# Inner-product feature interaction over embeddings, followed by a three-layer MLP

A Trainium2 kernel in raw Bass, and a series of changes to it. Each change is traced through the code, then its result is given.

The kernel handles 2048 rows in 8 steps of 256, each in two halves of 128. GpSimd fetches 21 fields by indirect DMA into `x`. The other 18 fields are looked up on TensorE by one-hot matmuls against tables split into three bf16 parts, which VectorE adds into `x`. Per half, TensorE transposes `x` in six units, ScalarE and VectorE split each unit into `xh` and `xl`, DMAs stack three copies into `xs`, and 16 projections are squared and summed into `z` for the MLP. Each engine but GpSimd follows its own sorted timetable, with the middle steps in a two-step loop, and counting semaphores order the engines and DMAs.

## The inputs

The reference program's inputs, by name, type and shape:

~~~text
dense_ctx: float32 [2048, 16]
ids: int32 [2048, 39]
tbl_0: float32 [125000, 64]
tbl_1: float32 [1250, 64]
tbl_2: float32 [1000, 64]
tbl_3: float32 [1000, 64]
tbl_4: float32 [1000, 64]
tbl_5: float32 [1000, 64]
tbl_6: float32 [1250, 64]
tbl_7: float32 [1250, 64]
tbl_8: float32 [1250, 64]
tbl_9: float32 [1000, 64]
tbl_10: float32 [1000, 64]
tbl_11: float32 [1250, 64]
tbl_12: float32 [1000, 64]
tbl_13: float32 [125000, 64]
tbl_14: float32 [12500, 64]
tbl_15: float32 [1250, 64]
tbl_16: float32 [1250, 64]
tbl_17: float32 [12500, 64]
tbl_18: float32 [125000, 64]
tbl_19: float32 [1000, 64]
tbl_20: float32 [1250, 64]
tbl_21: float32 [1000, 64]
tbl_22: float32 [12500, 64]
tbl_23: float32 [12500, 64]
tbl_24: float32 [1250, 64]
tbl_25: float32 [1250, 64]
tbl_26: float32 [1000, 64]
tbl_27: float32 [1250, 64]
tbl_28: float32 [1250, 64]
tbl_29: float32 [1250, 64]
tbl_30: float32 [1250, 64]
tbl_31: float32 [1250, 64]
tbl_32: float32 [12500, 64]
tbl_33: float32 [1250, 64]
tbl_34: float32 [1000, 64]
tbl_35: float32 [1250, 64]
tbl_36: float32 [1000, 64]
tbl_37: float32 [12500, 64]
tbl_38: float32 [12500, 64]
W_top1: float32 [144, 512]
b_top1: float32 [512]
W_top2: float32 [512, 256]
b_top2: float32 [256]
W_top3: float32 [256, 1]
L0_rec_inner_w: float32 [128, 39]
~~~

## The kernel

This version passes the check below.

~~~python
from contextlib import ExitStack
import concourse.bass as bass
import numpy as np
from concourse import mybir
F32 = mybir.dt.float32
BF16 = mybir.dt.bfloat16
F16 = mybir.dt.float16
F32R = mybir.dt.float32r
I32 = mybir.dt.int32
ALU = mybir.AluOpType
ACT = mybir.ActivationFunctionType
AX = mybir.AxisListType
P = 128
B, F, E, U = 2048, 39, 64, 128
D, H1, H2 = 16, 512, 256
TB = 128
NB = 2 * TB
STEPS = B // NB
KP = 125
WIDE = (slice(0, 112), slice(112, KP))
PAIR_CH = [8] * 6 + [10] * 3
PAIRS = len(PAIR_CH)
N_ONEHOT = 2 * PAIRS
PARTS = 3
GROUPS = [(0, 1), (2, 3), (4, 5), (6, 7), (8,)]
NG = len(GROUPS)
GROUP_OF = {k: g for g, pairs in enumerate(GROUPS) for k in pairs}
IDS_PARTS = (slice(0, 12), slice(12, N_ONEHOT))
IDS_LAST_GROUP = (2, NG - 1)
GATHERS = F - N_ONEHOT
J = 3
EG = 22
PITCH = J * EG
KT = J * F
UG = 4
UNITS = 6
WIDTH = [min(UG, EG - UG * u) for u in range(UNITS)]
ROWS_J = [J] * (UNITS - 1) + [2]
QUADS = 16
XS = 3
STACKED_BY = [3 * 16] * UNITS
STACKED_IN = [sum(STACKED_BY[k::XS]) for k in range(XS)]
SQUARES = QUADS // 2
SUMS = QUADS // 4
L = 2 * QUADS
START = -6.5
JOBS = [("look", (n // 2, n % 2), -3.9 + 1.5 * n) for n in range(2 * PAIRS)]
JOBS += [("mlp", part, at) for part, at in enumerate((22.3, 23, 23.8, 24.6))]
assert len(JOBS) % 2 == 0
UNIT_AT = [QUADS * h + 3 * u for h in range(2) for u in range(UNITS)]
TURN_AT = [at - 6 for at in UNIT_AT]
HIGH_LAG = 0.3
STACK_HIGH_LAG = 0.5
STACK_TOP_LAG = 0.9
LOW_LAG = 0.5
STACK_LOW_LAG = 0.8
JOB_LAG = 0.4
FILL_LAG = 0.6
READ_LAG = -0.2
HOT_AT = [(-9.5, -8.5), (-0.5, 0.7), (4, 5), (9.5, 10.5), (15.5, 16.5)]
IDS_AT = (6, 17.5)
LOOKS = 2 * PAIRS
MLP_READS = [2, 4, 6, 7]
MLPS = MLP_READS[-1]
def mlp_jobs(s):
    for n, (kind, part, at) in enumerate(JOBS):
        if kind == "mlp":
            yield n, at - 20 if isinstance(s, int) and s == STEPS - 1 else at
def timetable(rows, s):
    steps = [(at + k * L, k, name, n) for k in (-1, 0, 1) for at, name, n in rows(s + k)
             if START <= at + k * L < START + L]
    return [step[1:] for step in sorted(steps, key=lambda step: step[0])]
def build(nc, tables, ids, ids_by_field, ids16, dense_t, w_t, w1, b1, w2, b2, w3, out):
    with ExitStack() as ctx:
        def sb(name, shape, dt):
            return ctx.enter_context(nc.sbuf_tensor(name, shape, dt))
        def pb(name, shape, dt):
            return ctx.enter_context(nc.psum_tensor(name, shape, dt))
        def sem(name):
            return ctx.enter_context(nc.semaphore(name))
        x_all = sb("x_all", [P, 4, F * PITCH], F32)
        x = [x_all[:, k, :] for k in range(4)]
        x_slots = [t.rearrange("p (f c) -> p f c", c=PITCH) for t in x]
        sq_all = sb("sq_all", [P, 2, TB * 16], F32)
        sq = [sq_all[:, k, :].rearrange("p (b e) -> p b e", e=16) for k in range(2)]
        in_x = x_all[0:KP, 2:4, :].rearrange("p k c -> p (k c)")
        in_sq = sq_all[0:KP, :, :].rearrange("p k c -> p (k c)")
        STAGE = 2 * 10 * E
        homes = [in_x[:, k * STAGE:] for k in range(4)] + [in_sq[:, k * STAGE:] for k in range(3)]
        home_of = [0, 1, 2, 3, 4, 5, 6, 4, 5]
        stage = [homes[home_of[k]][:, 0:2 * ch * E].rearrange("p (q c e) -> p q c e", q=2, c=ch)
                 for k, ch in enumerate(PAIR_CH)]
        idx = [sb(f"idx{k}", [P, F], I32) for k in range(4)]
        idh = sb("idh", [KP, N_ONEHOT, NB], F16)
        onehot = [sb("onehot0", [KP, 8 * 4 * NB], BF16), sb("onehot1", [KP, 10 * 4 * NB], BF16)]
        hot_of = [onehot[g % 2][:, 0:PAIR_CH[pairs[0]] * 2 * len(pairs) * NB]
                  .rearrange("p (c q b) -> p c q b", c=PAIR_CH[pairs[0]], b=NB) for g, pairs in enumerate(GROUPS)]
        table = [sb(f"table{k}", [KP, 2, ch, PARTS, E], BF16) for k, ch in enumerate(PAIR_CH)]
        row_no = {ch: sb(f"row_no{ch}", [KP, ch], F32) for ch in sorted(set(PAIR_CH))}
        xh = [sb(f"xh{k}", [KT, TB * UG], F32R) for k in range(2)]
        xl = [sb(f"xl{k}", [KT, TB * UG], F32R) for k in range(2)]
        xs = [sb(f"xs{k}", [KT, J, TB * UG], F32R) for k in range(XS)]
        ws_f = sb("ws_f", [KT, U], F32)
        ws = sb("ws", [KT, U], F32R)
        ident = sb("ident", [P, P], F32)
        ones = sb("ones", [P, P], F32)
        zp = sb("zp", [P, TB, SUMS], F32)
        z = [sb(f"z{k}", [P, NB], F32) for k in range(2)]
        dense_f = sb("dense_f", [P, NB], F32)
        dense = sb("dense", [P, NB], F32R)
        y = sb("y", [1, NB], F32)
        w1z = sb("w1z", [P, H1], F32)
        w1d = sb("w1d", [P, H1], F32R)
        w2s = sb("w2s", [P, H1 // P, H2], F32)
        w3s = sb("w3s", [P, H2 // P], F32)
        b1s = sb("b1s", [P, H1 // P], F32)
        b2s = sb("b2s", [P, H2 // P], F32)
        h1 = sb("h1", [P, H1 // P, NB], F32)
        w1d_f = h1[:, 0:2, :].rearrange("p k c -> p (k c)")
        h2 = sb("h2", [P, H2 // P, NB], F32)
        ids_f = onehot[1][0:N_ONEHOT, 0:2 * B].bitcast(I32)
        ids_h = h1[0:N_ONEHOT, :, :].rearrange("p k c -> p (k c)").bitcast(F16)
        delta = [pb(f"delta{k}", [P, 2, TB, UG], F32) for k in range(2)]
        turned = [pb(f"turned{k}", [P, TB * UG], F32) for k in range(2)]
        side = [pb(f"side{k}", [P, 512], F32) for k in range(2)]
        idx_in = [sem(f"idx_in{k}") for k in range(4)]
        gathered = [sem(f"gathered{k}") for k in range(4)]
        ids_raw_in = sem("ids_raw_in")
        ids_half = sem("ids_half")
        ids16_out = sem("ids16_out")
        ids_in = [sem(f"ids_in{part}") for part in range(2)]
        tables_in = [sem(f"tables_in{k}") for k in range(PAIRS)]
        ws_in = sem("ws_in")
        w1d_in = sem("w1d_in")
        dense_in = sem("dense_in")
        rest_in = sem("rest_in")
        bias_in = sem("bias_in")
        stored = sem("stored")
        pads_zero = sem("pads_zero")
        ones_set = sem("ones_set")
        dense_zero = sem("dense_zero")
        w1d_zero = sem("w1d_zero")
        ident_set = sem("ident_set")
        rows_set = sem("rows_set")
        part1 = sem("part1")
        rest1 = sem("rest1")
        part2 = sem("part2")
        split = sem("split")
        hot = sem("hot")
        looked = sem("looked")
        filled = sem("filled")
        turned_up = sem("turned_up")
        xh_ready = sem("xh_ready")
        xl_ready = sem("xl_ready")
        stacked = [sem(f"stacked{k}") for k in range(XS)]
        dense_high = sem("dense_high")
        dense_low = sem("dense_low")
        w_high = sem("w_high")
        w_low = sem("w_low")
        projected = sem("projected")
        squared = sem("squared")
        summed = sem("summed")
        z_ready = sem("z_ready")
        mlp_done = sem("mlp_done")
        mlp_read = sem("mlp_read")
        out_row = out.rearrange("b o -> o b")
        at_units = lambda s: s * 2 * UNITS
        at_quads = lambda s: s * 2 * QUADS
        at_looks = lambda s: (s + 1) * LOOKS
        at_groups = lambda s: (s + 1) * NG
        at_mlps = lambda s: (s - 1) * 4
        at_reads = lambda s: (s - 1) * MLPS
        def in_range(s, first=0, last=STEPS - 1):
            return not isinstance(s, int) or first <= s <= last
        def wait(eng, semaphore, value):
            if not isinstance(value, int) or value > 0:
                eng.wait_ge(semaphore, value)
        def wait_stacked(eng, s, h, u):
            if u < 0:
                u += UNITS
                h -= 1
            if isinstance(s, int) and 2 * s + h < 0:
                return
            eng.wait_ge(stacked[u % XS], (s * 2 + h) * STACKED_IN[u % XS] + sum(STACKED_BY[u % XS:u + 1:XS]))
        def wait_projected(eng, s, h, u):
            if u < 0:
                u += UNITS
                h -= 1
            if isinstance(s, int) and 2 * s + h < 0:
                return
            eng.wait_ge(projected, at_quads(s) + QUADS * h + min(3 * u + 3, QUADS))
        def supersteps(eng, step, first, last):
            assert (last - first) % 2 == 1
            with eng.Fori(0, (last - first + 1) // 2) as i:
                for k in range(2):
                    step(i * 2 + (first + k), (first + k) % 2)
        with nc.Block() as block:
            @block.sync
            def _(sp):
                def load_idx(s, k):
                    sp.dma_start(idx[k][:, :], ids[bass.ds((s * 2 + k % 2) * TB, TB), :]).then_inc(idx_in[k], 16)
                def load_ids(s, part):
                    fields = IDS_PARTS[part]
                    src = ids16[bass.ds(s, 1), fields, :].rearrange("s f b -> (s f b)")
                    for rows in WIDE:
                        sp.dma_start(idh[rows, fields, :].rearrange("p f b -> p (f b)"),
                                     src.partition_broadcast(rows.stop - rows.start)).then_inc(ids_in[part], 16)
                def load_dense(s):
                    for i in range(4):
                        sp.dma_start(dense_f[32 * i:32 * i + D, :], dense_t[:, bass.ds((s - 1) * NB, NB)]).then_inc(dense_in, 16)
                def stack_high(s, h, u):
                    sp.wait_ge(xh_ready, at_units(s) + UNITS * h + u + 1)
                    sp.nop(nofuse=True)
                    wait_projected(sp, s, h, u - XS)
                    w = TB * WIDTH[u]
                    sp.dma_start(xs[u % XS][F:2 * F, :, 0:w].bitcast(F32),
                                 xh[u % 2][:, 0:w].bitcast(F32)).then_inc(stacked[u % XS], 16)
                def stack_low(s, h, u):
                    sp.wait_ge(xl_ready, at_units(s) + UNITS * h + u + 1)
                    w = TB * WIDTH[u]
                    sp.dma_start(xs[u % XS][2 * F:3 * F, :, 0:w].bitcast(F32),
                                 xl[u % 2][:, 0:w].bitcast(F32)).then_inc(stacked[u % XS], 16)
                load_idx(0, 0)
                load_idx(0, 1)
                for k, ch in enumerate(PAIR_CH):
                    if k >= 7:
                        sp.wait_ge(split, k - 3 + 1)
                    for q in range(2):
                        for rows in WIDE:
                            sp.dma_start(stage[k][rows, q, :, :], tables[2 * k + q].rearrange("(p c) e -> p c e", c=ch)[rows, :, :]).then_inc(tables_in[k], 16)
                    if k == 3:
                        for i in range(3):
                            sp.dma_start(ws_f[F * i:F * i + F, :], w_t).then_inc(ws_in, 16)
                load_idx(1, 2)
                load_idx(1, 3)
                sp.wait_ge(hot, 3)
                load_ids(1, 0)
                sp.wait_ge(w1d_zero, 1)
                for i in range(4):
                    sp.dma_start(w1d_f[32 * i:32 * i + D, :], w1[P:P + D, :]).then_inc(w1d_in, 16)
                sp.wait_ge(hot, NG)
                load_ids(1, 1)
                sp.dma_start(w1z[:, :], w1[0:P, :]).then_inc(rest_in, 16)
                sp.dma_start(w2s[:, :, :], w2.rearrange("(k p) n -> p k n", p=P)).then_inc(rest_in, 16)
                with nc.allow_non_contiguous_dma(reason="small vectors, once"):
                    sp.dma_start(w3s[:, :], w3.rearrange("(k p) o -> p (k o)", p=P)).then_inc(rest_in, 16)
                    sp.dma_start(b1s[:, :], b1.rearrange("(k p) -> p k", p=P)).then_inc(bias_in, 16)
                    sp.dma_start(b2s[:, :], b2.rearrange("(k p) -> p k", p=P)).then_inc(bias_in, 16)
                def rows(s):
                    todo = []
                    if in_range(s):
                        todo += [(at + STACK_HIGH_LAG, "stack high", U) for U, at in enumerate(TURN_AT)]
                        todo += [(at + STACK_LOW_LAG, "stack low", U) for U, at in enumerate(TURN_AT)]
                    if in_range(s, last=STEPS - 3):
                        todo += [(QUADS * h - 5, "idx", h) for h in range(2)]
                        todo += [(IDS_AT[part], "ids", part) for part in range(2)]
                    if in_range(s, first=1, last=STEPS):
                        todo += [(-6.4, "dense", 0)]
                    return todo
                def step(s, p):
                    for k, name, n in timetable(rows, s):
                        if name == "stack high":
                            stack_high(s + k, n // UNITS, n % UNITS)
                        elif name == "stack low":
                            stack_low(s + k, n // UNITS, n % UNITS)
                        elif name == "idx":
                            slot = 2 * ((p + k) % 2) + n
                            sp.wait_ge(gathered[slot], (s + k - (p + k) % 2 + 2) * (8 * GATHERS))
                            sp.nop(nofuse=True)
                            load_idx(s + k + 2, slot)
                        elif name == "ids":
                            sp.wait_ge(hot, at_groups(s + k) + IDS_LAST_GROUP[n] + 1)
                            sp.nop(nofuse=True)
                            load_ids(s + k + 2, n)
                        else:
                            wait(sp, dense_low, s + k - 1)
                            sp.nop(nofuse=True)
                            load_dense(s + k)
                sp.wait_ge(dense_zero, 1)
                step(0, 0)
                step(1, 1)
                supersteps(sp, step, 2, STEPS - 3)
                step(STEPS - 2, 0)
                step(STEPS - 1, 1)
                step(STEPS, 0)
                sp.wait_ge(stored, 16 * STEPS)
            @block.gpsimd
            def _(pool):
                def gather(s, p, first=False):
                    for h in range(2):
                        k = 2 * p + h
                        if not first:
                            pool.wait_ge(turned_up, at_units(s - 2) + UNITS * (h + 1))
                        pool.wait_ge(idx_in[k], 16 if first else s * 8 + (16 - 8 * p))
                        if not first:
                            pool.nop(nofuse=True)
                        for f in range(N_ONEHOT, F):
                            pool.indirect_dma_start(
                                x_slots[k][:, f, 0:E], None, tables[f],
                                bass.IndirectOffsetOnAxis(idx[k][:, f:f + 1], 0),
                            ).then_inc(gathered[k], 16)
                for ch, rows in row_no.items():
                    pool.iota(rows[:, :], [[1, ch]], base=0, channel_multiplier=ch,
                              allow_small_or_imprecise_dtypes=True).then_inc(rows_set, 1)
                pool.wait_ge(ones_set, 1)
                pool.affine_select(ident[:, :], ones[:, :], [[-1, P]], ALU.is_equal, 0.0,
                                   base=0, channel_multiplier=1).then_inc(ident_set, 1)
                gather(0, 0, first=True)
                pool.wait_ge(split, 4)
                pool.wait_ge(ids16_out, 16)
                gather(1, 1, first=True)
                supersteps(pool, gather, 2, STEPS - 1)
            @block.tensor
            def _(pe):
                def free_bank(s, n):
                    known = isinstance(s, int)
                    for back in range(3):
                        for m in reversed(range(n if back == 0 else len(JOBS))):
                            kind, what = JOBS[m][:2]
                            there = not known or (s - back >= 1 if kind == "mlp" else -1 <= s - back < STEPS - 1)
                            if m % 2 == n % 2 and there:
                                if kind == "look":
                                    pe.wait_ge(filled, at_looks(s - back) + 2 * what[0] + what[1] + 1)
                                else:
                                    pe.wait_ge(mlp_read, at_reads(s - back) + MLP_READS[what])
                                return
                def look_up(s, n, k, h):
                    free_bank(s, n)
                    g = GROUP_OF[k]
                    if h == 0:
                        pe.wait_ge(hot, at_groups(s) + g + 1)
                    if isinstance(s, int) and s == -1 and h == 0:
                        pe.wait_ge(split, k + 1)
                    for q in range(2):
                        for c in range(PAIR_CH[k]):
                            mm = pe.matmul(side[n % 2][:, q * PARTS * E:(q + 1) * PARTS * E],
                                           hot_of[g][:, c, 2 * (k - GROUPS[g][0]) + q, h * TB:(h + 1) * TB],
                                           table[k][:, q, c, :, :].rearrange("p r e -> p (r e)"),
                                           start=c == 0, stop=c == PAIR_CH[k] - 1)
                    mm.then_inc(looked, 1)
                def mlp(s, n, part, p):
                    if part == 0:
                        pe.wait_ge(z_ready, 2 * s)
                        pe.wait_ge(dense_low, s)
                    free_bank(s, n)
                    bank = side[n % 2]
                    if part < 2:
                        for m in range(2):
                            cols = slice((2 * part + m) * P, (2 * part + m + 1) * P)
                            o = bank[:, m * NB:(m + 1) * NB]
                            pe.matmul(o, w1z[:, cols], z[1 - p][:, :], start=True, stop=False)
                            mm = pe.matmul(o, w1d[:, cols], dense[:, :], start=False, stop=True)
                    elif part == 2:
                        for m in range(2):
                            for k in range(H1 // P):
                                if m == 0:
                                    pe.wait_ge(mlp_read, at_reads(s) + k + 1)
                                mm = pe.matmul(bank[:, m * NB:(m + 1) * NB], w2s[:, k, m * P:(m + 1) * P],
                                               h1[:, k, :], start=k == 0, stop=k == H1 // P - 1)
                    else:
                        for k in range(H2 // P):
                            pe.wait_ge(mlp_read, at_reads(s) + MLP_READS[1] + k + 1)
                            mm = pe.matmul(bank[0:1, 0:NB], w3s[:, k:k + 1], h2[:, k, :],
                                           start=k == 0, stop=k == H2 // P - 1)
                    mm.then_inc(mlp_done, 1)
                def transpose(s, h, u, p):
                    k = 2 * p + h
                    if u == 0:
                        pe.wait_ge(gathered[k], (s - p + 2) * (8 * GATHERS))
                        pe.wait_ge(filled, at_looks(s) + h - 1)
                    wait(pe, xl_ready, at_units(s) + UNITS * h + u - 1)
                    o = turned[u % 2][0:KT, 0:TB * WIDTH[u]].rearrange("p (b g) -> p b g", g=WIDTH[u])
                    for g in range(WIDTH[u]):
                        e0 = UG * u + g
                        mm = pe.transpose(o[:, :, g], x[k][:, e0:e0 + EG * (KT - 1) + 1:EG], ident[:, :])
                    mm.then_inc(turned_up, 1)
                def project(s, h, n):
                    u = min(n // 3, UNITS - 1)
                    if n % 3 == 0:
                        wait_stacked(pe, s, h, u)
                    if n % 2 == 0:
                        wait(pe, squared, (s * 2 + h) * SQUARES + n // 2 - 1)
                    o = delta[n // 2 % 2][:, n % 2, :, :]
                    if n < QUADS - 1:
                        mm = pe.matmul(o.rearrange("p b g -> p (b g)"), ws[:, :], xs[u % XS][:, n % 3, :], start=True, stop=True)
                    else:
                        for j in range(2):
                            mm = pe.matmul(o[:, :, 2 * j:2 * j + 2], ws[:, :],
                                           xs[u % XS][:, j, 0:2 * TB].rearrange("p (b g) -> p b g", g=2), start=True, stop=True)
                    mm.then_inc(projected, 1)
                def rows(s):
                    todo = []
                    if in_range(s):
                        todo += [(at, "transpose", U) for U, at in enumerate(TURN_AT)]
                        todo += [(n, "project", n) for n in range(2 * QUADS)]
                    if in_range(s, last=STEPS - 2):
                        todo += [(at + JOB_LAG, "look up", n) for n, (kind, _, at) in enumerate(JOBS) if kind == "look"]
                    if in_range(s, first=1, last=STEPS):
                        todo += [(at + JOB_LAG, "mlp", n) for n, at in mlp_jobs(s)]
                    return todo
                def step(s, p):
                    for k, name, n in timetable(rows, s):
                        if name == "transpose":
                            transpose(s + k, n // UNITS, n % UNITS, (p + k) % 2)
                        elif name == "project":
                            project(s + k, n // QUADS, n % QUADS)
                        elif name == "look up":
                            look_up(s + k, n, *JOBS[n][1])
                        else:
                            mlp(s + k, n, JOBS[n][1], (p + k) % 2)
                pe.wait_ge(ident_set, 1)
                for n, (kind, what, _) in enumerate(JOBS):
                    if kind == "look":
                        look_up(-1, n, *what)
                pe.wait_ge(pads_zero, 2)
                pe.wait_ge(w_low, 1)
                step(0, 0)
                pe.wait_ge(pads_zero, 4)
                pe.wait_ge(w_low, 3)
                pe.wait_ge(rest_in, 16 * 3)
                step(1, 1)
                supersteps(pe, step, 2, STEPS - 3)
                step(STEPS - 2, 0)
                step(STEPS - 1, 1)
                step(STEPS, 0)
            @block.scalar
            def _(act):
                def high_half(s, h, u):
                    act.wait_ge(turned_up, at_units(s) + UNITS * h + u + 1)
                    wait_stacked(act, s, h, u - 2)
                    w = TB * WIDTH[u]
                    act.activation(xh[u % 2][:, 0:w], turned[u % 2][0:KT, 0:w], ACT.Copy).then_inc(xh_ready, 1)
                def stack_top(s, h, u):
                    act.wait_ge(xh_ready, at_units(s) + UNITS * h + u + 1)
                    wait_projected(act, s, h, u - XS)
                    w = TB * WIDTH[u]
                    act.dma_start(xs[u % XS][0:F, :, 0:w].bitcast(F32),
                                  xh[u % 2][:, 0:w].bitcast(F32)).then_inc(stacked[u % XS], 16)
                def square(s, h, m):
                    act.wait_ge(projected, at_quads(s) + QUADS * h + 2 * m + 2)
                    if m % 2 == 0:
                        wait(act, summed, (s * 2 + h) * SUMS + m // 2 - 1)
                    to = sq[m // 2 % 2][:, :, 8 * (m % 2):8 * (m % 2) + 8].rearrange("p b (q g) -> p q b g", g=UG)
                    act.activation(to, delta[m % 2][:, :, :, :], ACT.Square).then_inc(squared, 1)
                def read_mlp(s, n, part, p):
                    act.wait_ge(mlp_done, at_mlps(s) + part + 1)
                    bank = side[n % 2]
                    if part < 3:
                        to, bias = ((h1, b1s), (h1, b1s), (h2, b2s))[part]
                        for m in range(2):
                            k = 2 * part + m if part < 2 else m
                            act.activation(to[:, k, :], bank[:, m * NB:(m + 1) * NB], ACT.Relu,
                                           bias=bias[:, k:k + 1]).then_inc(mlp_read, 1)
                    else:
                        wait(act, stored, 16 * (s - 1))
                        act.activation(y[:, :], bank[0:1, 0:NB], ACT.Copy).then_inc(mlp_read, 1)
                        act.wait_ge(mlp_read, at_reads(s) + MLPS)
                        act.dma_start(out_row[:, bass.ds((s - 1) * NB, NB)], y[:, :]).then_inc(stored, 16)
                def split_dense(s):
                    act.wait_ge(dense_in, 64 * s)
                    wait(act, mlp_done, at_mlps(s - 1) + 2)
                    act.activation(dense[:, :], dense_f[:, :], ACT.Copy).then_inc(dense_high, 1)
                def rows(s):
                    todo = []
                    if in_range(s):
                        todo += [(at + HIGH_LAG, "high half", U) for U, at in enumerate(TURN_AT)]
                        todo += [(at + STACK_TOP_LAG, "stack top", U) for U, at in enumerate(TURN_AT)]
                        todo += [(2 * m + 1.3, "square", m) for m in range(2 * SQUARES)]
                    if in_range(s, first=1, last=STEPS):
                        todo += [(at + JOB_LAG + READ_LAG, "read mlp", n) for n, at in mlp_jobs(s)]
                        todo += [(-5.2, "dense", 0)]
                    return todo
                def step(s, p):
                    for k, name, n in timetable(rows, s):
                        if name == "high half":
                            high_half(s + k, n // UNITS, n % UNITS)
                        elif name == "stack top":
                            stack_top(s + k, n // UNITS, n % UNITS)
                        elif name == "square":
                            square(s + k, n // SQUARES, n % SQUARES)
                        elif name == "read mlp":
                            read_mlp(s + k, n, JOBS[n][1], (p + k) % 2)
                        else:
                            split_dense(s + k)
                act.dma_start(ids_f, ids_by_field).then_inc(ids_raw_in, 16)
                act.wait_ge(ids_raw_in, 16)
                act.activation(ids_h, ids_f, ACT.Copy).then_inc(ids_half, 1)
                act.wait_ge(ids_half, 1)
                act.dma_start(ids16.rearrange("s f b -> f s b"), ids_h.rearrange("f (s b) -> f s b", b=NB)).then_inc(ids16_out, 16)
                act.wait_ge(ids16_out, 16)
                for part, fields in enumerate(IDS_PARTS):
                    src = ids16[0:1, fields, :].rearrange("s f b -> (s f b)")
                    for rows_ in WIDE:
                        act.dma_start(idh[rows_, fields, :].rearrange("p f b -> p (f b)"),
                                      src.partition_broadcast(rows_.stop - rows_.start)).then_inc(ids_in[part], 16)
                for k in range(PAIRS + 1):
                    if k < PAIRS:
                        act.wait_ge(tables_in[k], 2 * 16 * len(WIDE))
                        act.activation(table[k][:, :, :, 0, :], stage[k], ACT.Copy).then_inc(part1, 1)
                    if k:
                        act.wait_ge(rest1, k)
                        act.activation(table[k - 1][:, :, :, 1, :], stage[k - 1], ACT.Copy).then_inc(part2, 1)
                    if k == 5:
                        act.wait_ge(ws_in, 48)
                        act.activation(ws[:, :], ws_f[:, :], ACT.Copy).then_inc(w_high, 1)
                act.wait_ge(w1d_in, 64)
                act.activation(w1d[:, :], w1d_f, ACT.Copy).then_inc(w_high, 1)
                step(0, 0)
                act.wait_ge(bias_in, 32)
                step(1, 1)
                supersteps(act, step, 2, STEPS - 3)
                step(STEPS - 2, 0)
                step(STEPS - 1, 1)
                step(STEPS, 0)
            @block.vector
            def _(dve):
                def make_hot(s, g, part):
                    pairs = GROUPS[g]
                    ch = PAIR_CH[pairs[0]]
                    if part == 0:
                        dve.wait_ge(ids_in[g >= 3], (s + 2) * (16 * len(WIDE)))
                        if g >= 2:
                            dve.wait_ge(looked, at_looks(s) + 2 * GROUPS[g - 2][-1] + 2)
                        elif not (isinstance(s, int) and s == -1):
                            dve.wait_ge(looked, at_looks(s - 1) + 2 * GROUPS[4 if g == 0 else 3][-1] + 2)
                    for c in range(part * ch // 2, (part + 1) * ch // 2):
                        ins = dve.tensor_scalar(hot_of[g][:, c, :, :], idh[:, 2 * pairs[0]:2 * pairs[-1] + 2, :],
                                                row_no[ch][:, c:c + 1], None, ALU.is_equal)
                    if part == 1:
                        ins.then_inc(hot, 1)
                def low_half(s, h, u):
                    dve.wait_ge(xh_ready, at_units(s) + UNITS * h + u + 1)
                    w = TB * WIDTH[u]
                    dve.tensor_tensor(xl[u % 2][:, 0:w], turned[u % 2][0:KT, 0:w], xh[u % 2][:, 0:w].bitcast(F32),
                                      ALU.subtract).then_inc(xl_ready, 1)
                def fill(s, n, k, h, p):
                    dve.wait_ge(looked, at_looks(s) + 2 * k + h + 1)
                    parts = side[n % 2][:, 0:2 * PARTS * E].rearrange("p (q r e) -> p q e r", q=2, r=PARTS)
                    dve.tensor_reduce(x_slots[2 * p + h][:, 2 * k:2 * k + 2, 0:E], parts, AX.X, ALU.add).then_inc(filled, 1)
                def add_up(s, h, r, p):
                    dve.wait_ge(squared, (s * 2 + h) * SQUARES + 2 * r + 2)
                    if r == 0:
                        wait(dve, z_ready, 2 * s + h)
                    dve.tensor_reduce(zp[:, :, r], sq[r % 2], AX.X, ALU.add).then_inc(summed, 1)
                    if r == SUMS - 1:
                        dve.wait_ge(summed, (s * 2 + h) * SUMS + SUMS)
                        dve.tensor_reduce(z[p][:, h * TB:(h + 1) * TB], zp[:, :, :], AX.X, ALU.add).then_inc(z_ready, 1)
                def split_dense(s):
                    dve.wait_ge(dense_high, s)
                    dve.tensor_tensor(dense[64:P, :], dense_f[64:P, :], dense[64:P, :].bitcast(F32), ALU.subtract).then_inc(dense_low, 1)
                def rows(s):
                    todo = []
                    if in_range(s):
                        todo += [(at + LOW_LAG, "low half", U) for U, at in enumerate(TURN_AT)]
                        todo += [(4 * r + 3.8, "add up", r) for r in range(2 * SUMS)]
                    if in_range(s, last=STEPS - 2):
                        todo += [(at + FILL_LAG, "fill", n) for n, (kind, _, at) in enumerate(JOBS) if kind == "look"]
                        todo += [(at, "hot", (g, part)) for g in range(1, NG) for part, at in enumerate(HOT_AT[g])]
                    if in_range(s, last=STEPS - 3):
                        todo += [(L + at, "hot first", part) for part, at in enumerate(HOT_AT[0])]
                    if in_range(s, first=1, last=STEPS):
                        todo += [(-4.7, "dense", 0)]
                    return todo
                def step(s, p):
                    for k, name, n in timetable(rows, s):
                        if name == "low half":
                            low_half(s + k, n // UNITS, n % UNITS)
                        elif name == "add up":
                            add_up(s + k, n // SUMS, n % SUMS, (p + k) % 2)
                        elif name == "fill":
                            fill(s + k, n, *JOBS[n][1], (p + k + 1) % 2)
                        elif name == "hot":
                            make_hot(s + k, *n)
                        elif name == "hot first":
                            make_hot(s + k + 1, 0, n)
                        else:
                            split_dense(s + k)
                dve.memset(ones[:, :], 1.0).then_inc(ones_set, 1)
                dve.memset(dense_f[:, :], 0.0).then_inc(dense_zero, 1)
                for t in x_slots[0:2]:
                    dve.memset(t[:, :, E:PITCH], 0.0).then_inc(pads_zero, 1)
                dve.wait_ge(rows_set, len(row_no))
                make_hot(-1, 0, 0)
                make_hot(-1, 0, 1)
                dve.wait_ge(ids16_out, 16)
                dve.memset(w1d_f, 0.0).then_inc(w1d_zero, 1)
                def fill_first(pair):
                    for n, (kind, what, _) in enumerate(JOBS):
                        if kind == "look" and what[0] == pair:
                            fill(-1, n, *what, 0)
                for k in range(PAIRS + 1):
                    if k < PAIRS:
                        dve.wait_ge(part1, k + 1)
                        dve.tensor_tensor(stage[k], stage[k], table[k][:, :, :, 0, :], ALU.subtract).then_inc(rest1, 1)
                    if k:
                        dve.wait_ge(part2, k)
                        dve.tensor_tensor(table[k - 1][:, :, :, 2, :], stage[k - 1], table[k - 1][:, :, :, 1, :],
                                          ALU.subtract).then_inc(split, 1)
                    if k == 6:
                        dve.wait_ge(w_high, 1)
                        dve.tensor_tensor(ws[0:F, :], ws_f[0:F, :], ws[0:F, :].bitcast(F32), ALU.subtract).then_inc(w_low, 1)
                    if k >= 2:
                        fill_first(k - 2)
                    if k in (1, 3, 5, 7):
                        for part in range(2):
                            make_hot(-1, (k + 1) // 2, part)
                fill_first(PAIRS - 1)
                for t in x_slots[2:4]:
                    dve.memset(t[:, :, E:PITCH], 0.0).then_inc(pads_zero, 1)
                make_hot(0, 0, 0)
                make_hot(0, 0, 1)
                dve.wait_ge(w_high, 2)
                for i in (1, 3):
                    dve.tensor_tensor(w1d[32 * i:32 * i + D, :], w1d_f[32 * i:32 * i + D, :],
                                      w1d[32 * i:32 * i + D, :].bitcast(F32), ALU.subtract).then_inc(w_low, 1)
                step(0, 0)
                step(1, 1)
                supersteps(dve, step, 2, STEPS - 3)
                step(STEPS - 2, 0)
                step(STEPS - 1, 1)
                step(STEPS, 0)
def kernel(**inputs):
    import concourse.bacc as bacc
    from concourse.bass_utils import run_bass_kernel_spmd as run
    nc = bacc.Bacc("TRN2", target_bir_lowering=False, num_devices=1, dynamic_dma_scratch_size=8192)
    arrays = {}
    def put(name, a):
        a = np.ascontiguousarray(a)
        arrays[name] = a
        return nc.dram_tensor(name, a.shape, mybir.dt.from_np(a.dtype), kind="ExternalInput").ap()
    small = []
    for ch in PAIR_CH:
        small += [f for f in range(F) if inputs[f"tbl_{f}"].shape[0] == KP * ch and f not in small][:2]
    slots = small + [f for f in range(F) if f not in small]
    ids = np.asarray(inputs["ids"])
    tables = [put(f"tbl_{f}", inputs[f"tbl_{f}"]) for f in slots]
    args = [
        put("ids", ids[:, slots]),
        put("ids_by_field", ids[:, small].T),
        nc.dram_tensor("ids16", (STEPS, N_ONEHOT, NB), F16, kind="Internal").ap(),
        put("dense_t", np.asarray(inputs["dense_ctx"]).T),
        put("w_t", np.asarray(inputs["L0_rec_inner_w"])[:, slots].T),
    ]
    args += [put(n, inputs[n]) for n in ("W_top1", "b_top1", "W_top2", "b_top2", "W_top3")]
    out = nc.dram_tensor("out", (B, 1), F32, kind="ExternalOutput").ap()
    build(nc, tables, *args, out)
    r = run(nc, [arrays], core_ids=[0])
    return r.results[0]["out"]
~~~

## The check

Each version is built for the chip and then run in the instruction-level simulator with its race detector on. The run must end, and the outputs must be finite and agree with the reference within bounds. A version can fail by a data race (a PSUM bank conflict among them), a semaphore race, a deadlock, NaN or inf, wrong values, a read of memory that it has not written, or a refusal by the build. The simulator fills memory that was never written with NaN and refuses most reads of bytes that still belong to an earlier tile.

## Change 1, to the kernel above

~~~diff
--- before.py
+++ after.py
@@ -38,7 +38,7 @@
 ROWS_J = [J] * (UNITS - 1) + [2]
 QUADS = 16
 XS = 3
-STACKED_BY = [3 * 16] * UNITS
+STACKED_BY = [3 * n * 16 for n in ROWS_J]
 STACKED_IN = [sum(STACKED_BY[k::XS]) for k in range(XS)]
 SQUARES = QUADS // 2
 SUMS = QUADS // 4
@@ -213,13 +213,13 @@
                     sp.nop(nofuse=True)
                     wait_projected(sp, s, h, u - XS)
                     w = TB * WIDTH[u]
-                    sp.dma_start(xs[u % XS][F:2 * F, :, 0:w].bitcast(F32),
-                                 xh[u % 2][:, 0:w].bitcast(F32)).then_inc(stacked[u % XS], 16)
+                    for j in range(ROWS_J[u]):
+                        sp.dma_start(xs[u % XS][F:2 * F, j, 0:w].bitcast(F32), xh[u % 2][j:KT:J, 0:w].bitcast(F32)).then_inc(stacked[u % XS], 16)
                 def stack_low(s, h, u):
                     sp.wait_ge(xl_ready, at_units(s) + UNITS * h + u + 1)
                     w = TB * WIDTH[u]
-                    sp.dma_start(xs[u % XS][2 * F:3 * F, :, 0:w].bitcast(F32),
-                                 xl[u % 2][:, 0:w].bitcast(F32)).then_inc(stacked[u % XS], 16)
+                    for j in range(ROWS_J[u]):
+                        sp.dma_start(xs[u % XS][2 * F:3 * F, j, 0:w].bitcast(F32), xl[u % 2][j:KT:J, 0:w].bitcast(F32)).then_inc(stacked[u % XS], 16)
                 load_idx(0, 0)
                 load_idx(0, 1)
                 for k, ch in enumerate(PAIR_CH):
@@ -266,7 +266,6 @@
                         elif name == "idx":
                             slot = 2 * ((p + k) % 2) + n
                             sp.wait_ge(gathered[slot], (s + k - (p + k) % 2 + 2) * (8 * GATHERS))
-                            sp.nop(nofuse=True)
                             load_idx(s + k + 2, slot)
                         elif name == "ids":
                             sp.wait_ge(hot, at_groups(s + k) + IDS_LAST_GROUP[n] + 1)
@@ -434,8 +433,8 @@
                     act.wait_ge(xh_ready, at_units(s) + UNITS * h + u + 1)
                     wait_projected(act, s, h, u - XS)
                     w = TB * WIDTH[u]
-                    act.dma_start(xs[u % XS][0:F, :, 0:w].bitcast(F32),
-                                  xh[u % 2][:, 0:w].bitcast(F32)).then_inc(stacked[u % XS], 16)
+                    for j in range(ROWS_J[u]):
+                        act.dma_start(xs[u % XS][0:F, j, 0:w].bitcast(F32), xh[u % 2][j:KT:J, 0:w].bitcast(F32)).then_inc(stacked[u % XS], 16)
                 def square(s, h, m):
                     act.wait_ge(projected, at_quads(s) + QUADS * h + 2 * m + 2)
                     if m % 2 == 0:
~~~

Each stacking DMA is split into one DMA per row `j`, `STACKED_BY` is scaled by `ROWS_J`, and the nop before `load_idx` is removed. Two things are to be checked: whether the values in `wait_stacked` equal the increments that the split DMAs give `stacked[u % XS]`, and whether `load_idx` still starts only after the wait on `gathered[slot]` is met.

`stack_high`, `stack_low` and `stack_top` each issue `ROWS_J[u]` DMAs of 16, so a unit receives 144, and unit 5 receives 96. `STACKED_BY` holds exactly these, and `STACKED_IN` becomes 288, 288 and 240. In the first half `wait_stacked` asks 144 for unit 0, 288 for unit 3 and 240 for unit 5, each the full sum. Units do not mix on a semaphore: both queues pass `wait_projected` for unit `u - XS` first, whose projections had waited for that unit's full count. `stack_low` follows its `stack_high` on SP.

Rows `j:KT:J` are 39 of the 117 partitions, and they land in row `j`, as the flat order f * 3 + j did. Unit 5 omits `j` = 2; `project` reads only `range(2)` of it. The counts and data hold.

`load_idx` directly follows `sp.wait_ge(gathered[slot], ...)` on SP. A semaphore wait is served by the issuing sequencer before the DMA is dispatched, and the nop carried no condition. The load still starts only once the wait is met.

Verdict: it passes the check.

Result: the version passed the check.

## Change 2, on top of change 1

~~~diff
--- before.py
+++ after.py
@@ -118,7 +118,7 @@
         h1 = sb("h1", [P, H1 // P, NB], F32)
         w1d_f = h1[:, 0:2, :].rearrange("p k c -> p (k c)")
         h2 = sb("h2", [P, H2 // P, NB], F32)
-        ids_f = onehot[1][0:N_ONEHOT, 0:2 * B].bitcast(I32)
+        ids_f = x_all[0:N_ONEHOT, 3, 512:512 + B].bitcast(I32)
         ids_h = h1[0:N_ONEHOT, :, :].rearrange("p k c -> p (k c)").bitcast(F16)
         delta = [pb(f"delta{k}", [P, 2, TB, UG], F32) for k in range(2)]
         turned = [pb(f"turned{k}", [P, TB * UG], F32) for k in range(2)]
@@ -210,7 +210,6 @@
                         sp.dma_start(dense_f[32 * i:32 * i + D, :], dense_t[:, bass.ds((s - 1) * NB, NB)]).then_inc(dense_in, 16)
                 def stack_high(s, h, u):
                     sp.wait_ge(xh_ready, at_units(s) + UNITS * h + u + 1)
-                    sp.nop(nofuse=True)
                     wait_projected(sp, s, h, u - XS)
                     w = TB * WIDTH[u]
                     for j in range(ROWS_J[u]):
@@ -269,16 +268,14 @@
                             load_idx(s + k + 2, slot)
                         elif name == "ids":
                             sp.wait_ge(hot, at_groups(s + k) + IDS_LAST_GROUP[n] + 1)
-                            sp.nop(nofuse=True)
                             load_ids(s + k + 2, n)
                         else:
                             wait(sp, dense_low, s + k - 1)
-                            sp.nop(nofuse=True)
                             load_dense(s + k)
                 sp.wait_ge(dense_zero, 1)
                 step(0, 0)
-                step(1, 1)
-                supersteps(sp, step, 2, STEPS - 3)
+                supersteps(sp, step, 1, STEPS - 4)
+                step(STEPS - 3, 1)
                 step(STEPS - 2, 0)
                 step(STEPS - 1, 1)
                 step(STEPS, 0)
@@ -417,9 +414,7 @@
                 pe.wait_ge(pads_zero, 4)
                 pe.wait_ge(w_low, 3)
                 pe.wait_ge(rest_in, 16 * 3)
-                step(1, 1)
-                supersteps(pe, step, 2, STEPS - 3)
-                step(STEPS - 2, 0)
+                supersteps(pe, step, 1, STEPS - 2)
                 step(STEPS - 1, 1)
                 step(STEPS, 0)
             @block.scalar
@@ -506,9 +501,7 @@
                 act.activation(w1d[:, :], w1d_f, ACT.Copy).then_inc(w_high, 1)
                 step(0, 0)
                 act.wait_ge(bias_in, 32)
-                step(1, 1)
-                supersteps(act, step, 2, STEPS - 3)
-                step(STEPS - 2, 0)
+                supersteps(act, step, 1, STEPS - 2)
                 step(STEPS - 1, 1)
                 step(STEPS, 0)
             @block.vector
@@ -538,8 +531,6 @@
                     dve.tensor_reduce(x_slots[2 * p + h][:, 2 * k:2 * k + 2, 0:E], parts, AX.X, ALU.add).then_inc(filled, 1)
                 def add_up(s, h, r, p):
                     dve.wait_ge(squared, (s * 2 + h) * SQUARES + 2 * r + 2)
-                    if r == 0:
-                        wait(dve, z_ready, 2 * s + h)
                     dve.tensor_reduce(zp[:, :, r], sq[r % 2], AX.X, ALU.add).then_inc(summed, 1)
                     if r == SUMS - 1:
                         dve.wait_ge(summed, (s * 2 + h) * SUMS + SUMS)
@@ -613,8 +604,8 @@
                     dve.tensor_tensor(w1d[32 * i:32 * i + D, :], w1d_f[32 * i:32 * i + D, :],
                                       w1d[32 * i:32 * i + D, :].bitcast(F32), ALU.subtract).then_inc(w_low, 1)
                 step(0, 0)
-                step(1, 1)
-                supersteps(dve, step, 2, STEPS - 3)
+                supersteps(dve, step, 1, STEPS - 4)
+                step(STEPS - 3, 1)
                 step(STEPS - 2, 0)
                 step(STEPS - 1, 1)
                 step(STEPS, 0)
~~~

`ids_f` moves into slot 3 of `x_all`, three sync-engine nops and the `z_ready` wait in `add_up` are dropped, and four loops now start at step 1. Two things are to be checked: whether the loads of `stage[2]` and `stage[3]` are ordered against every use of `ids_f`, and whether the loops' waits at `s` = 1, as in `free_bank` and `split_dense`, are satisfiable and sufficient.

The new `ids_f` takes partitions 0 to 17 and elements 512 to 2559 of slot 3. In the flat view `in_x`, slot 3 begins at 39 * 66 = 2574, so this is 3086 to 5133. `stage[2]` begins at 2 * 1280 = 2560, and its `q` = 1 part is 3072 to 3583, inside that range from 3086. `stage[3]`, 3840 to 4863, lies wholly in it. On ACT the ids are loaded and read by `act.activation(ids_h, ids_f, ACT.Copy)`, which signals `ids_half`. SP issues table loads with no wait before `k >= 7`. The load into `stage[2]` can overwrite ids still being read: a data race on `x_all`, harmful on a chip too.

At `s` = 1, `free_bank` asks `mlp_read` for (1 - 2) * 7 + 6 = -1 and `split_dense` asks `mlp_done` for -2. Both are negative; the banks are still covered by the wait on `hot` for group 0, which VectorE signals after `fill` 16 and 17 of step 0, and `dense` has no reader yet.

Dropping the `z_ready` wait is a second fault: in step 7's second half nothing else orders `zp[:, :, 0]` after the previous half's reduction. The table loads run before `step(0, 0)`, so `x_all` is met first.

Verdict: it fails with a data race.

Result: the version failed with a data race.

~~~text
RaceCondition: Single-core race (core 0)
WRITE(x_all) without proper synchronization with prior op READ(x_all) which is Activation instruction #2, but this WRITE is only synchronized with Activation instructions through #0. The current op is SDMA packets on HWDGE queue of SP (qSPDynamicHW) engines 0,1,2,3,4,5,6,7,8,9,10,11,12,13,14,15 (#12 on engine 0).
Prior Instruction I-3894 : ACT Activation wait:S[ids_raw_in]>=16 out=[dt.float16@h1_set:[[2048, 18], [1, 2048]]] in=[dt.int32@x_all_set+8234:[[10296, 18], [1, 2048]], 0, 1, 0] func=ActivationFunctionType.Copy  update:S[ids_half]++1
[cut]
~~~

## Change 3, on top of change 1

~~~diff
--- before.py
+++ after.py
@@ -210,7 +210,6 @@
                         sp.dma_start(dense_f[32 * i:32 * i + D, :], dense_t[:, bass.ds((s - 1) * NB, NB)]).then_inc(dense_in, 16)
                 def stack_high(s, h, u):
                     sp.wait_ge(xh_ready, at_units(s) + UNITS * h + u + 1)
-                    sp.nop(nofuse=True)
                     wait_projected(sp, s, h, u - XS)
                     w = TB * WIDTH[u]
                     for j in range(ROWS_J[u]):
@@ -266,6 +265,7 @@
                         elif name == "idx":
                             slot = 2 * ((p + k) % 2) + n
                             sp.wait_ge(gathered[slot], (s + k - (p + k) % 2 + 2) * (8 * GATHERS))
+                            sp.nop(nofuse=True)
                             load_idx(s + k + 2, slot)
                         elif name == "ids":
                             sp.wait_ge(hot, at_groups(s + k) + IDS_LAST_GROUP[n] + 1)
~~~

The nop after the `xh_ready` wait in `stack_high` is removed, and the nop before `load_idx` is put back. Two things are to be checked: whether the first DMA of `stack_high` still starts only after both `xh_ready` and `wait_projected` are met, and whether the `xh_ready` wait still holds that DMA where `wait_projected` emits no wait.

`stack_high` emits `sp.wait_ge(xh_ready, at_units(s) + UNITS * h + u + 1)`, then `wait_projected`, then its row DMAs, all on SP. Semaphore waits are served by the issuing sequencer before a DMA is dispatched, so two waits in a row both precede the first DMA, and the later rows come behind it. The nop held no condition. `high_half` adds one to `xh_ready` as each unit's copy completes, so 12s + 6h + u + 1 is this unit's own number. `wait_projected` names unit `u - XS`, the last reader of `xs[u % XS]`; for unit 3 of step 0 it asks for 3. Both hold the DMA.

`wait_projected` returns without a wait only where `2 * s + h < 0`: step 0, first half, units 0, 1 and 2, where `h` has become -1. There the `xh_ready` wait, for 1, 2 or 3, stands directly in front of the first DMA. `xs[0]` to `xs[2]` have had no projection yet, so no reader needs protecting. The nop now before `load_idx` lies between its wait and its DMA and alters no order.

Verdict: it passes the check.

Result: the version passed the check.

## Change 4, to the kernel above

~~~diff
--- before.py
+++ after.py
@@ -28,6 +28,7 @@
 IDS_PARTS = (slice(0, 12), slice(12, N_ONEHOT))
 IDS_LAST_GROUP = (2, NG - 1)
 GATHERS = F - N_ONEHOT
+BATCH = 4
 J = 3
 EG = 22
 PITCH = J * EG
@@ -295,6 +296,11 @@
                         if not first:
                             pool.nop(nofuse=True)
                         for f in range(N_ONEHOT, F):
+                            done = 16 * (f - N_ONEHOT)
+                            if done and (f - N_ONEHOT) % BATCH == 0:
+                                pool.wait_ge(gathered[k], done if first else (s - p) * (8 * GATHERS) + done)
+                                if not first:
+                                    pool.nop(nofuse=True)
                             pool.indirect_dma_start(
                                 x_slots[k][:, f, 0:E], None, tables[f],
                                 bass.IndirectOffsetOnAxis(idx[k][:, f:f + 1], 0),
~~~

`gather` now waits on `gathered[k]` before every fourth indirect DMA of a half until all earlier gathers of that half are counted. Two things are to be checked: whether each value waited for on `gathered[k]` is the sum of all increments issued to it by then, and whether `(s - p) * (8 * GATHERS)` equals the slot's total from earlier steps.

`f` runs from 18 to 38, so the new wait stands at `f` = 22, 26, 30, 34 and 38, with `done` = 64, 128, 192, 256 and 320. At `f` = 22 exactly four DMAs of this visit have been issued to `gathered[k]`, each worth 16, and 4 * 16 = 64. The same holds at each later stop: 16 * (f - 18) is everything issued so far. The count can reach the value only when every engine of every issued gather has posted its increment, so no subset satisfies it. Pool waits there for its own DMAs alone, already dispatched, so no circle can form.

A visit issues 21 gathers, 336 increments. Slot `k` = 2 * p + h is visited at steps p, p + 2 and so on, giving (s - p) / 2 earlier visits and 168 * (s - p) increments, which is `(s - p) * (8 * GATHERS)`. The two first visits have `s` equal to `p` and offset 0, matching `done if first`. The 336 per visit is unchanged, so the waits of `transpose` and of the `idx` reload on `gathered` still name whole visits.

Verdict: it passes the check.

Result: the version passed the check.

## Change 5, on top of change 1

~~~diff
--- before.py
+++ after.py
@@ -38,7 +38,7 @@
 ROWS_J = [J] * (UNITS - 1) + [2]
 QUADS = 16
 XS = 3
-STACKED_BY = [3 * n * 16 for n in ROWS_J]
+STACKED_BY = [3 * 16] * UNITS
 STACKED_IN = [sum(STACKED_BY[k::XS]) for k in range(XS)]
 SQUARES = QUADS // 2
 SUMS = QUADS // 4
@@ -266,6 +266,7 @@
                         elif name == "idx":
                             slot = 2 * ((p + k) % 2) + n
                             sp.wait_ge(gathered[slot], (s + k - (p + k) % 2 + 2) * (8 * GATHERS))
+                            sp.nop(nofuse=True)
                             load_idx(s + k + 2, slot)
                         elif name == "ids":
                             sp.wait_ge(hot, at_groups(s + k) + IDS_LAST_GROUP[n] + 1)
~~~

`STACKED_BY` is set to three increments of 16 per unit while the stacking DMAs stay split by row, and the nop before `load_idx` is put back. Two things are to be checked: whether the values in `wait_stacked` are reached only when every DMA into the awaited `xs` unit has landed, and whether `high_half` overwrites `xh` only after its stacking DMAs have read it.

In `step(0, 0)` unit 0 is stacked into `xs[0]` by three row DMAs from each of `stack_high`, `stack_low` and `stack_top`: nine DMAs, 144 increments on `stacked[0]`. `STACKED_BY` now says 48, so `wait_stacked(pe, 0, 0, 0)` in front of the first projection asks for 48. Any three of the nine, or partial increments of more, can supply it while the others are in flight. PE may pass with the `xl` rows, partitions 78 to 116 of `xs[0]`, not yet landed: a semaphore race on `stacked[0]` that would also give a chip wrong data. For unit 3 the value is 96, less than unit 0 alone provides.

`high_half` for unit 2 rewrites `xh[0]` after `wait_stacked` for unit 0, the same 48, so row DMAs may still be reading it. This second place is broken by the same arithmetic. PE meets it first: the third transpose comes directly before projection 0 in its timetable, and `high_half` must first see `turned_up` at 3 from that transpose.

Verdict: it fails with a semaphore race.

Result: the version failed with a semaphore race.

~~~text
SemaphoreRace: PE (I-2085) waits for semaphore $144 stacked0 >= 48, which can be met by Activation (I-4990) (incremented it to 16), SP (I-116) (incremented it to 32), Activation (I-4991) (incremented it to 48) and also by SP (I-120) (incremented it to 112), SP (I-121) (incremented it to 128), SP (I-122) (incremented it to 144): on hardware the wait may pass after either.
~~~

## Change 6, on top of change 1

~~~diff
--- before.py
+++ after.py
@@ -266,6 +266,7 @@
                         elif name == "idx":
                             slot = 2 * ((p + k) % 2) + n
                             sp.wait_ge(gathered[slot], (s + k - (p + k) % 2 + 2) * (8 * GATHERS))
+                            sp.nop(nofuse=True)
                             load_idx(s + k + 2, slot)
                         elif name == "ids":
                             sp.wait_ge(hot, at_groups(s + k) + IDS_LAST_GROUP[n] + 1)
@@ -277,8 +278,8 @@
                             load_dense(s + k)
                 sp.wait_ge(dense_zero, 1)
                 step(0, 0)
-                step(1, 1)
-                supersteps(sp, step, 2, STEPS - 3)
+                supersteps(sp, step, 1, STEPS - 4)
+                step(STEPS - 3, 1)
                 step(STEPS - 2, 0)
                 step(STEPS - 1, 1)
                 step(STEPS, 0)
~~~

The sync engine's loop now covers steps 1 to `STEPS - 4`, step `STEPS - 3` is written out, and the nop before `load_idx` is put back. Two things are to be checked: whether the waits and DRAM offsets computed from the loop register at `s` = 1 match those of the written-out step, and whether each step runs once with the parity its `idx` slots need.

At `s` = 1 the register form evaluates the same expressions. The `idx` wait is (1 - 1 + 2) * 168 = 336, and `load_idx(3, slot)` starts at row 768 or 896. `load_ids(3, n)` waits for `hot` at 13 and 15, and `load_dense(1)` reads from column 0. Unit 0's `wait_projected` asks 32 - 16 + 12 = 28. `in_range` is always true for a register, but step 0's `dense` row would fall at -38.4, outside the window from -6.5 to 25.5, so no extra entry appears. `wait(sp, dense_low, s + k - 1)` is now emitted with value 0, met at once. The waits and offsets match.

`supersteps(sp, step, 1, STEPS - 4)` makes two trips over steps 1, 2, 3 and 4 with `p` = 1, 0, 1, 0, and its assertion sees 3 % 2 = 1. `step(STEPS - 3, 1)` is step 5; steps 6, 7 and 8 follow. Each runs once with `p` = s % 2. `idx` entries, at -5 and 11, occur only with `k` = 0, so their slots are 2 * p + n, the pair that `gather(s + 2, p)` reads.

Verdict: it passes the check.

Result: the version passed the check.

## Change 7, on top of change 1

~~~diff
--- before.py
+++ after.py
@@ -118,7 +118,7 @@
         h1 = sb("h1", [P, H1 // P, NB], F32)
         w1d_f = h1[:, 0:2, :].rearrange("p k c -> p (k c)")
         h2 = sb("h2", [P, H2 // P, NB], F32)
-        ids_f = onehot[1][0:N_ONEHOT, 0:2 * B].bitcast(I32)
+        ids_f = x_all[0:N_ONEHOT, 3, 512:512 + B].bitcast(I32)
         ids_h = h1[0:N_ONEHOT, :, :].rearrange("p k c -> p (k c)").bitcast(F16)
         delta = [pb(f"delta{k}", [P, 2, TB, UG], F32) for k in range(2)]
         turned = [pb(f"turned{k}", [P, TB * UG], F32) for k in range(2)]
@@ -266,6 +266,7 @@
                         elif name == "idx":
                             slot = 2 * ((p + k) % 2) + n
                             sp.wait_ge(gathered[slot], (s + k - (p + k) % 2 + 2) * (8 * GATHERS))
+                            sp.nop(nofuse=True)
                             load_idx(s + k + 2, slot)
                         elif name == "ids":
                             sp.wait_ge(hot, at_groups(s + k) + IDS_LAST_GROUP[n] + 1)
~~~

`ids_f` moves from `onehot[1]` to slot 3 of `x_all`, and the nop before `load_idx` is put back. Two things are to be checked: whether the conversion into `ids_h` is finished before slot 3 is written by `gather` and the pad memsets, and whether the table loads into `stage[2]` and `stage[3]` are ordered against the load and read of `ids_f`.

ACT loads `ids_f`, converts it, waits for `ids_half`, writes `ids16` from `ids_h` and signals `ids16_out`. `pool.wait_ge(ids16_out, 16)` precedes `gather(1, 1, first=True)`, and VectorE passes `dve.wait_ge(ids16_out, 16)` before the memsets of `x_slots[2:4]`. Both come after the finished conversion, so the first place holds.

`homes` cuts the flat view `in_x` every 1280 elements: `stage[2]` is 2560 to 3583 and `stage[3]` is 3840 to 4863. Slot 3 begins at 39 * 66 = 2574, so the new `ids_f` is 3086 to 5133 on partitions 0 to 17. It shares 498 elements per partition with the `q` = 1 part of `stage[2]` and covers all of `stage[3]` on those partitions.

SP issues the table loads after two `load_idx` calls, and its loop has no wait until `k >= 7`. Nothing on SP names `ids_raw_in`, `ids_half` or `ids16_out` before them. The load into `stage[2]` can therefore write while `act.activation(ids_h, ids_f, ACT.Copy)` reads: a data race on `x_all`. Ids could turn into table values, or table rows into ids, on a chip as well.

Verdict: it fails with a data race.

Result: the version failed with a data race.

~~~text
RaceCondition: Single-core race (core 0)
WRITE(x_all) without proper synchronization with prior op READ(x_all) which is Activation instruction #2, but this WRITE is only synchronized with Activation instructions through #0. The current op is SDMA packets on HWDGE queue of SP (qSPDynamicHW) engines 0,1,2,3,4,5,6,7,8,9,10,11,12,13,14,15 (#12 on engine 0).
Prior Instruction I-4965 : ACT Activation wait:S[ids_raw_in]>=16 out=[dt.float16@h1_set:[[2048, 18], [1, 2048]]] in=[dt.int32@x_all_set+8234:[[10296, 18], [1, 2048]], 0, 1, 0] func=ActivationFunctionType.Copy  update:S[ids_half]++1
[cut]
~~~

## Change 8, on top of change 1

~~~diff
--- before.py
+++ after.py
@@ -38,7 +38,7 @@
 ROWS_J = [J] * (UNITS - 1) + [2]
 QUADS = 16
 XS = 3
-STACKED_BY = [3 * n * 16 for n in ROWS_J]
+STACKED_BY = [3 * 16] * UNITS
 STACKED_IN = [sum(STACKED_BY[k::XS]) for k in range(XS)]
 SQUARES = QUADS // 2
 SUMS = QUADS // 4
@@ -218,8 +218,8 @@
                 def stack_low(s, h, u):
                     sp.wait_ge(xl_ready, at_units(s) + UNITS * h + u + 1)
                     w = TB * WIDTH[u]
-                    for j in range(ROWS_J[u]):
-                        sp.dma_start(xs[u % XS][2 * F:3 * F, j, 0:w].bitcast(F32), xl[u % 2][j:KT:J, 0:w].bitcast(F32)).then_inc(stacked[u % XS], 16)
+                    sp.dma_start(xs[u % XS][2 * F:3 * F, :, 0:w].bitcast(F32),
+                                 xl[u % 2][:, 0:w].bitcast(F32)).then_inc(stacked[u % XS], 16)
                 load_idx(0, 0)
                 load_idx(0, 1)
                 for k, ch in enumerate(PAIR_CH):
@@ -266,6 +266,7 @@
                         elif name == "idx":
                             slot = 2 * ((p + k) % 2) + n
                             sp.wait_ge(gathered[slot], (s + k - (p + k) % 2 + 2) * (8 * GATHERS))
+                            sp.nop(nofuse=True)
                             load_idx(s + k + 2, slot)
                         elif name == "ids":
                             sp.wait_ge(hot, at_groups(s + k) + IDS_LAST_GROUP[n] + 1)
~~~

`stack_low` goes back to one DMA per unit and `STACKED_BY` to 48, `stack_high` and `stack_top` stay split by row, and the nop before `load_idx` returns. Two things are to be checked: whether the values in `wait_stacked` match the increments the three functions together give `stacked[u % XS]`, and whether `xh` and `xl` are rewritten only after their stacking DMAs have read them.

Unit 0 gets three DMAs from `stack_high`, three from `stack_top` and one from `stack_low`: seven DMAs, 112 increments on `stacked[0]`. For unit 5 it is five DMAs, 80 increments. `STACKED_BY` says 48 for every unit, so `wait_stacked` in front of PE's first projection asks for 48. Three row DMAs of `xh`, or any other mixture adding up to 48, can meet it while four DMAs are outstanding. PE may then read partitions 78 to 116 of `xs[0]` before `stack_low` has landed: a semaphore race on `stacked[0]`, and wrong operands on a chip. Unit 3 asks for 96, which unit 0 alone exceeds.

`high_half` for unit 2 rewrites `xh[0]` behind the same 48, and `low_half` rewrites `xl[0]` behind that unit's `xh_ready`. Neither is held until unit 0's DMAs have read their sources, so the second place is broken too. PE's wait is met first: projection 0 follows the third transpose directly on PE, while `high_half` for unit 2 needs `turned_up` at 3 from that transpose.

Verdict: it fails with a semaphore race.

Result: the version failed with a semaphore race.

~~~text
SemaphoreRace: PE (I-1953) waits for semaphore $144 stacked0 >= 48, which can be met by Activation (I-4858) (incremented it to 16), SP (I-116) (incremented it to 32), Activation (I-4859) (incremented it to 48) and also by Activation (I-4860) (incremented it to 80), SP (I-118) (incremented it to 96), SP (I-120) (incremented it to 112): on hardware the wait may pass after either.
~~~
